# A change to a kernel

A Trainium2 kernel in raw Bass. Each change is traced through the code before it is run; then its result is given, and at the end why.

## The inputs

From the reference program:

~~~python
kernel_name = 'mk_decoder_postln_d1_seqx_r8_0b9aef'
~~~

The reference program's inputs, by name, type and shape:

~~~text
x: float32 [16, 256, 128]
ctx_1024: float32 [16, 1601, 128]
L0_attn_Wr: float32 [128, 128]
L0_attn_Wk: float32 [128, 128]
L0_attn_Wv: float32 [128, 128]
L0_attn_Wo: float32 [128, 128]
L0_attn_decay: float32 [128]
L0_attn_ln_w: float32 [128]
L0_xattn_Wq: float32 [128, 1024]
L0_xattn_bq: float32 [1024]
L0_xattn_Wk: float32 [128, 1024]
L0_xattn_bk: float32 [1024]
L0_xattn_Wv: float32 [128, 1024]
L0_xattn_bv: float32 [1024]
L0_xattn_Wo: float32 [1024, 128]
L0_xattn_bo: float32 [128]
L0_ffn_Wr: float32 [128, 8]
L0_ffn_W1: float32 [8, 128, 512]
L0_ffn_W2: float32 [8, 512, 128]
~~~

## The kernel

This version passes the check below. Parts that the changes do not touch are left out, as marked.

~~~python
from contextlib import ExitStack
import concourse.bass as bass
from concourse import mybir
P = 128
F32 = mybir.dt.float32
F32R = mybir.dt.float32r
I32 = mybir.dt.int32
ALU = mybir.AluOpType
ACT = mybir.ActivationFunctionType
AX = mybir.AxisListType
HELD = 1
class Chain:
    def __init__(self, eng, sem):
        self.eng, self.sem, self.base, self.steps = eng, sem, 0, 0
    def __call__(self, instruction):
        instruction.then_inc(self.sem, 1)
        self.steps += 1
        self.eng.wait_ge(self.sem, self.base + self.steps)
    def enter(self, turn, per_turn):
        self.start = self.base + self.steps
        self.base, self.steps, self.per_turn = self.start + turn * per_turn, 0, per_turn
    def leave(self, turns):
        assert self.steps == self.per_turn, (self.steps, self.per_turn)
        self.base, self.steps = self.start + turns * self.per_turn, 0
def decoder_layer(nc, x, ctx, Wr, Wk, Wv, Wo, decay, ln_w, xWq, xbq, xWk, xbk, xWv, xbv, xWo, xbo,
                  fWr, fW1, fW2, out):
    B, T, D = x.shape
    KEYS = ctx.shape[1]
    AD = xWq.shape[1]
    DH = 64
    H = AD // DH
    NJ = H // 2
    QT = T // P
    KT = -(-KEYS // P)
    KREM = KEYS - (KT - 1) * P
    NT = B * QT
    E = fWr.shape[1]
    F = fW1.shape[2]
    FC = F // P
    CAP = max(-(-B * T // E), 1)
    ST = CAP // P
    SLOTS = E * CAP
    AB = B // 2
    ATILES = 2 * QT
    AN = 2 * T
    SCALE = DH ** -0.5
    NG = NT // 4
    assert D == P and QT == 2 and H == 16 and CAP % P == 0 and B % 2 == 0 and ATILES == 4
    CH = (KEYS - 1) // 4
    assert 4 * CH + 1 == KEYS and CH % 2 == 0
    KEY0 = [0, CH, 2 * CH, 3 * CH]
    WID = [CH, CH, CH + 2, CH + 2]
    KPAD = KEYS + 1
    xe_dram = nc.dram_tensor("slots_in", [SLOTS, D], F32, kind="Internal").ap()
    ye_dram = nc.dram_tensor("slots_out", [SLOTS + 1, D], F32, kind="Internal").ap()
    with ExitStack() as stack:
        def sb(name, shape, dt=F32):
            return stack.enter_context(nc.sbuf_tensor(name, shape, dt))
        def sem(name):
            return stack.enter_context(nc.semaphore(name))
        ps = stack.enter_context(nc.psum_tensor("ps", [P, 8, 512], F32))
        ident = sb("ident", [P, P])
# ... lines 63 to 102 left out
        prob_T = sb("prob_T", [P, 2, KT, T])
# ... lines 104 to 117 left out
        ctx_raw = sb("ctx_raw", [P, KT, P])
        ctx_f = sb("ctx_f", [P, KEYS])
        ctx_hi = sb("ctx_hi", [P, KPAD], F32R)
        ctx_lo = sb("ctx_lo", [P, KPAD], F32R)
        x1T_cur = sb("x1T_cur", [P, T])
        m_cur = sb("m_cur", [P, 2, P])
        qb_cur = sb("qb_cur", [P, 2])
        q_hi = sb("q_hi", [P, 2, T], F32R)
        q_lo = sb("q_lo", [P, 2, T], F32R)
        r_cur = sb("r_cur", [P, QT, 2])
        prob = sb("prob", [P, 2, KT * P])
        v_pair = sb("v_pair", [P, KT, P])
# ... lines 130 to 135 left out
        rspread = sb("rspread", [P, QT, P])
        rdT = sb("rdT", [P, QT, P])
# ... lines 138 to 196 left out
        ctx_in = sem("ctx_in")
        ctx_tr = sem("ctx_tr")
        ctx_hi_ok = sem("ctx_hi_ok")
        ctx_f_ok = sem("ctx_f_ok")
        ctx_lo_ok = sem("ctx_lo_ok")
        x1T_staged = sem("x1T_staged")
        m_staged = sem("m_staged")
        q_ps = sem("q_ps")
        q_hi_ok = sem("q_hi_ok")
        q_lo_ok = sem("q_lo_ok")
# ... lines 207 to 210 left out
        ring_full = sem("ring_full")
        ring_act = sem("ring_act")
        ring_dve = sem("ring_dve")
        rden_ok = sem("rden_ok")
        pv_ok = sem("pv_ok")
        rdT_ok = sem("rdT_ok")
        norm_ok = sem("norm_ok")
        y_ps = sem("y_ps")
        y_read = sem("y_read")
# ... lines 220 to 243 left out
        g_pow = sem("g_pow")
        g_ready = sem("g_ready")
        g_out = sem("g_out")
        V_TILES = [list(range(4 * c, min(4 * c + 4, KT))) for c in range(-(-KT // 4))]
        NC = len(V_TILES)
        assert NC == 4
        CHUNKS = ([("v", 0, 0), ("v", 0, 1)] + [("t", 0, c) for c in range(NC)] +
                  [("v", 0, 2), ("v", 0, 3)] + [("t", u, c) for u in (1, 2, 3) for c in range(NC)])
        OWNER = {}
        for i, (kind, u, c) in enumerate(CHUNKS):
            OWNER[i] = "act" if (kind == "v" and c == 0) or (kind == "t" and c in (0, 2)) else "dve"
        NRING = len(CHUNKS)
        RING_ACT = sum(OWNER[i] == "act" for i in range(NRING))
        RING_DVE = NRING - RING_ACT
        AT = {key: i for i, key in enumerate(CHUNKS)}
        def emptied(i):
            n = sum(OWNER[k] == "act" for k in range(i + 1))
            return n, i + 1 - n
        N_LOADS = 18
        C_IN = ctx.rearrange("b k d -> (b k) d")
        block = stack.enter_context(nc.Block())
        @block.sync
        def _(sp):
            for held in (f_out, g_out,):
                sp.sem_inc(held, HELD)
            def load(dst, src):
                sp.dma_start(dst, src).then_inc(weights_in, 16)
            for m, w in enumerate((Wr, Wk, Wv, Wo)):
                load(w_rows[:, m, :], w)
# ... lines 273 to 283 left out
            load(fwr_sb[:, :], fWr)
            sp.wait_ge(consts_ready, 1)
            for s in range(SLOTS // P):
                sp.dma_start(xe_dram[s * P:(s + 1) * P, :], zeros[:, :]).then_inc(slots_zeroed, 16)
            sp.dma_start(ye_dram[SLOTS:SLOTS + 1, :], zeros[0:1, :]).then_inc(slots_zeroed, 16)
            with sp.Fori(0, AB) as i:
                sp.wait_ge(a_xs_free, i + HELD)
                sp.dma_start(xs[:, :, :], x[bass.ds(i * 2, 2)].rearrange(
                    "b (t p) d -> p (b t) d", p=P)).then_inc(a_x, 16)
            with sp.Fori(0, B) as b:
                sp.wait_ge(ctx_tr, b * NC + HELD)
                rows = C_IN[bass.ds(b * KEYS, KEYS)]
                sp.dma_start(ctx_raw[:, 0:KT - 1, :], C_IN[bass.ds(b * KEYS, (KT - 1) * P)].rearrange(
                    "(t p) d -> p t d", p=P)).then_inc(ctx_in, 16)
                sp.dma_start(ctx_raw[0:KREM, KT - 1, :],
                             C_IN[bass.ds(b * KEYS + (KT - 1) * P, KREM)]).then_inc(ctx_in, 16)
            sp.wait_ge(c_scatter, 16 * NT)
            with sp.Fori(0, E // 2) as i:
                for s in range(2):
                    sp.wait_ge(f_y, i * 2 + HELD)
                    sp.dma_start(xe[:, s, :, :], xe_dram[bass.ds(i * (2 * CAP) + s * CAP, CAP)].rearrange(
                        "(t p) d -> p t d", p=P)).then_inc(f_in[s], 16)
                    sp.dma_start(w1_sb[:, s, :], fW1[bass.ds(i * 2 + s, 1)].rearrange(
                        "o d f -> (o d) f")).then_inc(f_in[s], 16)
                    sp.dma_start(w2_sb[:, s, :, :], fW2[bass.ds(i * 2 + s, 1)].rearrange(
                        "o (c p) d -> p (o c) d", p=P)).then_inc(f_in[s], 16)
                for s in range(2):
                    sp.wait_ge(f_y_sb, i * 2 + s + 1 + HELD)
                    sp.dma_start(ye_dram[bass.ds(i * (2 * CAP) + s * CAP, CAP)].rearrange(
                        "(t p) d -> p t d", p=P), ye[:, s, :, :]).then_inc(f_out, 16)
            with sp.Fori(0, NG) as g:
                sp.wait_ge(g_ready, g + 1)
                sp.dma_start(out[bass.ds(g * 2, 2)].rearrange("b (t p) d -> p (b t) d", p=P),
                             x1s[:, :, :]).then_inc(g_out, 16)
            sp.wait_ge(g_out, 16 * NG + HELD)
        @block.gpsimd
        def _(pool):
# ... lines 321 to 332 left out
            nc.gpsimd.iota(iota8[:, :, :], pattern=[[0, NT], [1, E]], base=0, channel_multiplier=0,
                           allow_small_or_imprecise_dtypes=True).then_inc(masks_ready, 1)
            own(nc.gpsimd.memset(v_pair[:, KT - 1, :], 0.0))
            own(nc.gpsimd.memset(prob[:, 0, :], 0.0))
            nc.gpsimd.memset(prob[:, 1, :], 0.0).then_inc(masks_ready, 1)
            pool.wait_ge(masks_ready, 4)
            def power(dst, src, ready, count, done):
                pool.wait_ge(ready, count)
                nc.gpsimd.tensor_tensor(dst, src, minus_half[:, 0:src.shape[-1]], ALU.pow).then_inc(done, 1)
            with pool.Fori(0, AB) as i:
                power(rms[:, :], ms[:, :], a_var, i * 2 + 1, a_pow)
                power(rstd[:, :], ve[:, :], a_var, i * 2 + 2, a_pow)
                pool.wait_ge(a_x1, i + 1)
                nc.gpsimd.tensor_copy(x_all[:, bass.ds(i * 4, 4), :], x1s[:, :, :]).then_inc(a_x1_kept, 1)
            def stage_tokens(b):
                pool.wait_ge(q_ps, b * NJ + HELD)
                nc.gpsimd.tensor_copy(x1T_cur[:, :], x1T_all[:, bass.ds(b * T, T)]).then_inc(x1T_staged, 1)
            def stage_pair(pair, j):
                pool.wait_ge(consts_ready, 1)
                pool.wait_ge(q_ps, pair + HELD)
                pool.wait_ge(q_hi_ok, pair + HELD)
                pool.wait_ge(q_lo_ok, pair + HELD)
                nc.gpsimd.tensor_copy(m_cur[:, :, :], m_tab[:, bass.ds(j * 2, 2), :]).then_inc(m_staged, 1)
                nc.gpsimd.tensor_copy(qb_cur[:, :], qb_tab[:, bass.ds(j * 2, 2)]).then_inc(m_staged, 1)
            pool.wait_ge(a_x1T_kept, AB + HELD)
            stage_tokens(0)
# ... lines 359 to 368 left out
            with pool.Fori(0, NG) as g:
                pool.wait_ge(x2_ok, B)
                pool.wait_ge(c_tr, g + HELD)
                nc.gpsimd.tensor_copy(hrow[:, :, :], x_all[:, bass.ds(g * 4, 4), :]).then_inc(c_staged, 1)
            pool.wait_ge(slots_zeroed, 16 * (SLOTS // P + 1))
            pool.wait_ge(c_dest, 1)
# ... lines 375 to 386 left out
        def _(act):
# ... lines 388 to 392 left out
            act.wait_ge(setup_tr, 1)
            copy(w_T[:, 0:3, :], ps[:, 0, 0:3 * P].rearrange("p (m n) -> p m n", m=3)).then_inc(setup_ev_act, 1)
            act.wait_ge(setup_tr, 2)
            copy(wq_T[:, :, :], ps[:, 1:3, :].rearrange("p a (b n) -> p (a b) n", n=P)).then_inc(setup_ev_act, 1)
            act.wait_ge(setup_mm, 1)
            nc.scalar.mul(m_tab[:, :, :], ps[:, 0:4, :].rearrange("p a (b n) -> p (a b) n", n=P), SCALE)\
                .then_inc(tables_act, 1)
            with act.Fori(0, AB) as i:
                act.wait_ge(a_xT_ps, i + 1)
                copy(xT[:, :], ps[:, 0, :]).then_inc(a_xT, 1)
                act.wait_ge(a_rkv, i * 3 + 1)
                nc.scalar.activation(th[:, :], ps[:, 1, :], ACT.Tanh, scale=0.5).then_inc(a_gate, 1)
                act.wait_ge(a_rkv, i * 3 + 2)
                copy(ksb[:, :], ps[:, 2, :]).then_inc(a_gate, 1)
                act.wait_ge(a_y, i + 1)
                nc.scalar.activation(ysq[:, :], y[:, :], ACT.Square).then_inc(a_ysq, 1)
                act.wait_ge(a_x1T_ps, i + 1 + HELD)
                copy(x1Ts[:, :], ps[:, 6, :]).then_inc(a_x1T, 1)
                copy(x1T_all[:, bass.ds(i * AN, AN)], ps[:, 6, :]).then_inc(a_x1T_kept, 1)
            def query_high(n_pairs):
                act.wait_ge(q_ps, n_pairs + HELD)
                nc.scalar.activation(q_hi[:, 0, :], ps[:, 7, 0:T], ACT.Identity, bias=qb_cur[:, 0:1])
                nc.scalar.activation(q_hi[:, 1, :], ps[:, 7, T:2 * T], ACT.Identity, bias=qb_cur[:, 1:2])\
                    .then_inc(q_hi_ok, 1)
            act.wait_ge(m_staged, 2)
            query_high(1)
            with act.Fori(0, B) as b:
                for c, tiles in enumerate(V_TILES):
                    n = sum(P if k < KT - 1 else KREM for k in tiles)
                    k0 = tiles[0] * P
                    act.wait_ge(ctx_tr, b * NC + c + 1 + HELD)
                    copy(ctx_hi[:, k0:k0 + n], ps[:, 4 + c % 2, 0:n]).then_inc(ctx_hi_ok, 1)
                    copy(ctx_f[:, k0:k0 + n], ps[:, 4 + c % 2, 0:n]).then_inc(ctx_f_ok, 1)
                with act.Fori(0, NJ) as j:
                    pair = b * NJ + j
                    def ring(key):
                        i = AT[key]
                        if OWNER[i] != "act":
                            return
                        kind, u, c = key
                        act.wait_ge(ring_full, pair * NRING + i + 1)
                        src = ps[:, 4 + i % 2, :].rearrange("p (k n) -> p k n", n=P)
                        tiles = V_TILES[c]
                        if kind == "v":
                            copy(v_pair[:, tiles[0]:tiles[-1] + 1, :], src[:, 0:len(tiles), :])\
                                .then_inc(ring_act, 1)
                        else:
                            copy(prob_T[:, u % 2, tiles[0]:tiles[-1] + 1, u // 2 * P:u // 2 * P + P],
                                 src[:, 0:len(tiles), :]).then_inc(ring_act, 1)
                    def exps(u):
                        act.wait_ge(row_max, pair * 4 + u + 1)
                        bias = nbias[:, u % 2:u % 2 + 1]
                        nc.scalar.activation(prob[:, u % 2, 0:2 * CH].rearrange("p (a k) -> p a k", a=2),
                                             ps[:, 0:2, 0:CH], ACT.Exp, bias=bias,
                                             accum_out=esum[:, u, 0:1]).then_inc(exp_low, 1)
                        nc.scalar.activation(prob[:, u % 2, 2 * CH:3 * CH + 1], ps[:, 2, 0:CH + 1], ACT.Exp,
                                             bias=bias, accum_out=esum[:, u, 1:2]).then_inc(exp_high, 1)
                        nc.scalar.activation(prob[:, u % 2, 3 * CH + 1:KEYS], ps[:, 3, 1:CH + 1], ACT.Exp,
                                             bias=bias, accum_out=esum[:, u, 2:3]).then_inc(exp_high, 1)
                    def spread(qt):
                        act.wait_ge(pv_ok, pair * 2 + qt + 1)
                        copy(rdT[:, qt, :], ps[:, 6 + qt, P:2 * P]).then_inc(rdT_ok, 1)
                    ring(("v", 0, 0))
                    exps(0)
                    for c in range(NC):
                        ring(("t", 0, c))
                    exps(1)
                    for c in range(NC):
                        ring(("t", 1, c))
                    exps(2)
                    for c in range(NC):
                        ring(("t", 2, c))
                    exps(3)
                    act.wait_ge(scores, pair * 8 + 8)
                    act.wait_ge(m_staged, pair * 2 + 4)
                    query_high(pair + 2)
                    spread(0)
                    for c in range(NC):
                        ring(("t", 3, c))
                    spread(1)
            with act.Fori(0, NG) as g:
                act.wait_ge(c_tr, g + 1 + HELD)
                copy(x1Ts[:, :], ps[:, 0, :]).then_inc(c_xT, 1)
            act.wait_ge(c_lm, 1)
            nc.scalar.activation(ex[:, :, :], lm[:, :, :], ACT.Exp).then_inc(c_exp, 1)
            with act.Fori(0, E // 2) as i:
                for s in range(2):
                    act.wait_ge(f_tr, i * 2 + s + 1)
                    copy(xeT[:, s, :], ps[:, 0 + s, 0:CAP]).then_inc(f_xT, 1)
                    for f in range(FC):
                        act.wait_ge(f_h, i * (2 * FC) + s * FC + f + 1)
                        nc.scalar.activation(hT[:, s, f, :], ps[:, 2 + f, 0:CAP], ACT.Relu).then_inc(f_relu, 1)
        @block.vector
        def _(dve):
# ... lines 487 to 539 left out
            def carry_wait():
                v.memset(pad[:, :], 0.0)
            def moments(tiles):
                for t in range(tiles):
                    last = v.bn_stats(stats[:, t, :], hrow[:, t, :])
                own(last)
                carry_wait()
                for t in range(tiles):
                    last = v.bn_aggr(mv[:, t, :], stats[:, t, :])
                own(last)
            flat = lambda a: a[:, :, :].rearrange("p b t -> p (b t)")
            with dve.Fori(0, AB) as i:
# ... lines 552 to 573 left out
                for t in range(4):
                    last = v.tensor_scalar(x1s[:, t, :], hrow[:, t, :], mv[:, t, 0:1], rstd[:, t:t + 1],
                                           ALU.subtract, ALU.mult)
                    last.then_inc(a_x1, 1) if t == 3 else last.then_inc(a_r, 1) if t == 0 else None
                dve.wait_ge(a_r_ps, i + 1)
                v.tensor_tensor(r_all[:, bass.ds(i * 4, 4), :],
# ... lines 580 to 583 left out
            def query_low(n_pairs):
                dve.wait_ge(q_hi_ok, n_pairs + HELD)
                for h in range(2):
                    last = v.scalar_tensor_tensor(q_lo[:, h, :], ps[:, 7, h * T:h * T + T], qb_cur[:, h:h + 1],
                                                  q_hi[:, h, :].bitcast(F32), ALU.add, ALU.subtract)
                last.then_inc(q_lo_ok, 1)
            dve.wait_ge(m_staged, 2)
            query_low(1)
            PAIR_STEPS = 1 + 4 * 2 + 2 * 2
            with dve.Fori(0, B) as b:
                for c, tiles in enumerate(V_TILES):
                    n = sum(P if k < KT - 1 else KREM for k in tiles)
                    k0 = tiles[0] * P
                    dve.wait_ge(ctx_f_ok, b * NC + c + 1)
                    v.tensor_tensor(ctx_lo[:, k0:k0 + n], ctx_f[:, k0:k0 + n],
                                    ctx_hi[:, k0:k0 + n].bitcast(F32), ALU.subtract).then_inc(ctx_lo_ok, 1)
                start = own.base + own.steps
                EPI = 1 + 2 + 1
                with dve.Fori(0, NJ) as j:
                    pair = b * NJ + j
                    own.base, own.steps = start + b * (NJ * PAIR_STEPS + EPI) + j * PAIR_STEPS, 0
                    def ring(key):
                        i = AT[key]
                        if OWNER[i] != "dve":
                            return
                        kind, u, c = key
                        dve.wait_ge(ring_full, pair * NRING + i + 1)
                        src = ps[:, 4 + i % 2, :].rearrange("p (k n) -> p k n", n=P)
                        tiles = V_TILES[c]
                        if kind == "v":
                            rows = KREM if tiles[-1] == KT - 1 else P
                            v.tensor_copy(v_pair[0:rows, tiles[0]:tiles[-1] + 1, :],
                                          src[0:rows, 0:len(tiles), :]).then_inc(ring_dve, 1)
                        else:
                            v.tensor_copy(prob_T[:, u % 2, tiles[0]:tiles[-1] + 1, u // 2 * P:u // 2 * P + P],
                                          src[:, 0:len(tiles), :]).then_inc(ring_dve, 1)
                    def maxima(u):
                        s = u % 2
                        dve.wait_ge(scores, pair * 8 + 2 * u + 1)
                        v.tensor_reduce(mx[:, s, 0:1], ps[:, 0:2, 0:CH], AX.XY, ALU.max)
                        dve.wait_ge(scores, pair * 8 + 2 * u + 2)
                        own(v.tensor_reduce(mx[:, s, 1:2], ps[:, 2:4, 0:CH + 1], AX.XY, ALU.max))
                        own(v.tensor_reduce(nmx[:, s:s + 1], mx[:, s, :], AX.X, ALU.max, negate=True))
                        r = r_cur[:, u // 2, u % 2:u % 2 + 1]
                        v.scalar_tensor_tensor(nbias[:, s:s + 1], nmx[:, s:s + 1], r, r, ALU.subtract,
                                               ALU.add).then_inc(row_max, 1)
                    def row_sums(qt):
                        dve.wait_ge(exp_high, pair * 8 + 4 * qt + 4 + HELD)
                        own(v.tensor_reduce(den[:, 2 * qt:2 * qt + 2], esum[:, 2 * qt:2 * qt + 2, :], AX.X, ALU.add))
                        own(v.reciprocal(rden[:, 2 * qt:2 * qt + 2], den[:, 2 * qt:2 * qt + 2]))
                        v.tensor_copy(rspread[:, qt, :].rearrange("p (h d) -> p h d", h=2),
                                      rden[:, 2 * qt:2 * qt + 2, None].broadcast_to([P, 2, DH])).then_inc(rden_ok, 1)
                    def normalise(qt):
                        dve.wait_ge(rdT_ok, pair * 2 + qt + 1)
                        v.tensor_tensor(heads_T[:, bass.ds(j, 1), qt * P:qt * P + P],
                                        ps[:, 6 + qt, 0:P].rearrange("p (a n) -> p a n", a=1),
                                        rdT[:, qt:qt + 1, :], ALU.mult).then_inc(norm_ok, 1)
                    own(v.tensor_copy(r_cur[:, :, :], r_all[:, bass.ds(b * QT, QT), bass.ds(j * 2, 2)]))
                    maxima(0)
                    ring(("v", 0, 1))
                    maxima(1)
                    for c in range(NC):
                        ring(("t", 0, c))
                    ring(("v", 0, 2))
                    ring(("v", 0, 3))
                    maxima(2)
                    row_sums(0)
                    for c in range(NC):
                        ring(("t", 1, c))
                    maxima(3)
                    for c in range(NC):
                        ring(("t", 2, c))
                    query_low(pair + 2)
                    normalise(0)
                    for c in range(NC):
                        ring(("t", 3, c))
                    row_sums(1)
                    normalise(1)
                assert own.steps == PAIR_STEPS, own.steps
                own.base, own.steps = start + b * (NJ * PAIR_STEPS + EPI) + NJ * PAIR_STEPS, 0
                dve.wait_ge(y_ps, b + 1)
                dve.wait_ge(a_x1_kept, AB + HELD)
                own(v.tensor_tensor(hrow[:, 0:QT, :], ps[:, 6, 0:QT * P].rearrange("p (t n) -> p t n", n=P),
                                    bo_all[:, None, :].broadcast_to([P, QT, P]), ALU.add))
                v.tensor_tensor(hrow[:, 0:QT, :], hrow[:, 0:QT, :], x_all[:, bass.ds(b * QT, QT), :], ALU.add)\
                    .then_inc(y_read, 1)
                dve.wait_ge(y_read, b + 1 + HELD)
                moments(QT)
                v.tensor_scalar(ve[:, 0:QT], mv[:, 0:QT, 1], 1e-5, None, ALU.add).then_inc(b_var, 1)
# ... lines 673 to 677 left out
                carry_wait()
                v.tensor_copy(x_all[:, bass.ds(b * QT, QT), :], hrow[:, 0:QT, :]).then_inc(x2_ok, 1)
                assert own.steps == EPI, own.steps
            own.base, own.steps = start + B * (NJ * PAIR_STEPS + EPI), 0
# ... lines 682 to 745 left out
        def _(pe):
# ... lines 747 to 781 left out
            with pe.Fori(0, AB) as i:
# ... lines 783 to 787 left out
                for m in range(3):
                    mm(ps[:, 1 + m, :], w_T[:, m, :], xT[:, :], start=True, stop=True).then_inc(a_rkv, 1)
                pe.wait_ge(a_y, i + 1)
                for t in range(4):
# ... lines 792 to 804 left out
                for t in range(4):
                    last = mm(ps[:, 7, t * H:t * H + H], x1Ts[:, t * P:t * P + P], kb_tab[:, :], start=True, stop=True)
                last.then_inc(a_r_ps, 1)
            pe.wait_ge(a_r, AB * 3 + HELD)
            pe.wait_ge(a_x1T_kept, AB + HELD)
            def queries():
                for h in range(2):
                    last = mm(ps[:, 7, h * T:h * T + T], m_cur[:, h, :], x1T_cur[:, :], start=True, stop=True)
                last.then_inc(q_ps, 1)
            pe.wait_ge(x1T_staged, 1)
            pe.wait_ge(m_staged, 2)
            queries()
            with pe.Fori(0, B) as b:
                pe.wait_ge(ctx_in, b * 32 + 32)
                pe.wait_ge(ring_act, b * (NJ * RING_ACT) + HELD)
                pe.wait_ge(ring_dve, b * (NJ * RING_DVE) + HELD)
                for c, tiles in enumerate(V_TILES):
                    if c >= 2:
                        pe.wait_ge(ctx_f_ok, b * NC + c - 1)
                    for n, k in enumerate(tiles):
                        rows = P if k < KT - 1 else KREM
                        last = tr(ps[:, 4 + c % 2, n * P:n * P + rows], ctx_raw[0:rows, k, :],
                                  ident[0:rows, 0:rows])
                    last.then_inc(ctx_tr, 1)
                with pe.Fori(0, NJ) as j:
                    pair = b * NJ + j
                    def unit_scores(u):
                        h, q0 = u % 2, u // 2 * P
                        for half in range(2):
                            if half == 0:
                                pe.wait_ge(exp_low, pair * 4 + u + HELD)
                            else:
                                pe.wait_ge(exp_high, pair * 8 + 2 * u + HELD)
                            for c in (2 * half, 2 * half + 1):
                                o = ps[:, c, 0:WID[c]]
                                k0, k1 = KEY0[c], KEY0[c] + WID[c]
                                mm(o, q_hi[:, h, q0:q0 + P], ctx_hi[:, k0:k1], start=True, stop=False)
                                mm(o, q_hi[:, h, q0:q0 + P], ctx_lo[:, k0:k1], start=False, stop=False)
                                last = mm(o, q_lo[:, h, q0:q0 + P], ctx_hi[:, k0:k1], start=False, stop=True)
                            last.then_inc(scores, 1)
                    def ring(key):
                        i = AT[key]
                        kind, u, c = key
                        na, nd = emptied(i - 2) if i >= 2 else emptied(NRING + i - 2)
                        turn = pair * NRING
                        if i >= 2:
                            if OWNER[i - 2] == "act":
                                pe.wait_ge(ring_act, pair * RING_ACT + na + HELD)
                            else:
                                pe.wait_ge(ring_dve, pair * RING_DVE + nd + HELD)
                        else:
                            pe.wait_ge(ring_act, pair * RING_ACT + HELD)
                            pe.wait_ge(ring_dve, pair * RING_DVE + HELD)
                        bank = 4 + i % 2
                        for n, k in enumerate(V_TILES[c]):
                            if kind == "v":
                                rows = P if k < KT - 1 else KREM
                                last = mm(ps[0:rows, bank, n * P:n * P + P], ctx_f[:, k * P:k * P + rows],
                                          wv_rows[:, bass.ds(j * P, P)], start=True, stop=True)
                            else:
                                last = tr(ps[:, bank, n * P:n * P + P], prob[:, u % 2, k * P:k * P + P], ident[:, :])
                        last.then_inc(ring_full, 1)
                    def transposed(u):
                        for c in range(NC):
                            if c == 0:
                                pe.wait_ge(exp_low, pair * 4 + u + 1 + HELD)
                            if c == 1:
                                pe.wait_ge(exp_high, pair * 8 + 2 * u + 2 + HELD)
                            ring(("t", u, c))
                    def values(qt, last_chunk):
                        na, nd = emptied(AT[last_chunk])
                        pe.wait_ge(ring_act, pair * RING_ACT + na + HELD)
                        pe.wait_ge(ring_dve, pair * RING_DVE + nd + HELD)
                        bank = 6 + qt
                        for k in range(KT):
                            for h in range(2):
                                mm(ps[h * DH:h * DH + DH, bank, 0:P], v_pair[:, k, h * DH:h * DH + DH],
                                   prob_T[:, h, k, qt * P:qt * P + P], start=(k == 0), stop=(k == KT - 1))
                        pe.wait_ge(rden_ok, pair * 2 + qt + 1)
                        tr(ps[:, bank, P:2 * P], rspread[:, qt, :], ident[:, :]).then_inc(pv_ok, 1)
                    pe.wait_ge(ctx_f_ok, b * NC + NC)
                    pe.wait_ge(ctx_lo_ok, b * NC + NC)
                    pe.wait_ge(q_lo_ok, pair + 1 + HELD)
                    unit_scores(0)
                    ring(("v", 0, 0))
                    ring(("v", 0, 1))
                    unit_scores(1)
                    transposed(0)
                    ring(("v", 0, 2))
                    ring(("v", 0, 3))
                    unit_scores(2)
                    transposed(1)
                    pe.wait_ge(m_staged, pair * 2 + 4)
                    pe.wait_ge(norm_ok, pair * 2 + HELD)
                    queries()
                    unit_scores(3)
                    transposed(2)
                    pe.wait_ge(y_read, b + HELD)
                    values(0, ("t", 1, NC - 1))
                    transposed(3)
                    pe.wait_ge(q_lo_ok, pair + 2 + HELD)
                    values(1, ("t", 3, NC - 1))
                pe.wait_ge(norm_ok, b * (2 * NJ) + 2 * NJ + HELD)
                for qt in range(QT):
                    for jj in range(NJ):
                        last = mm(ps[:, 6, qt * P:qt * P + P], heads_T[:, jj, qt * P:qt * P + P],
                                  wo_rows[:, jj, :], start=(jj == 0), stop=(jj == NJ - 1))
                last.then_inc(y_ps, 1)
            pe.wait_ge(y_read, B + HELD)
            pe.wait_ge(q_lo_ok, B * NJ + 1 + HELD)
            with pe.Fori(0, NG) as g:
                pe.wait_ge(c_staged, g + 1)
# ... lines 917 to 925 left out
            hot = rk[:, :, :].rearrange("p t e -> p (t e)")
            mm(ps[:, 0, 0:NT * E], tri[:, :], hot, start=True, stop=True).then_inc(c_rank_ps, 1)
            mm(ps[:, 1, 0:NT * E], ones[:, :], hot, start=True, stop=True).then_inc(c_rank_ps, 1)
            pe.wait_ge(c_dest, 1)
            with pe.Fori(0, E // 2) as i:
# ... lines 931 to 947 left out
_INS = ['x', 'ctx_1024', 'L0_attn_Wr', 'L0_attn_Wk', 'L0_attn_Wv', 'L0_attn_Wo', 'L0_attn_decay', 'L0_attn_ln_w',
        'L0_xattn_Wq', 'L0_xattn_bq', 'L0_xattn_Wk', 'L0_xattn_bk', 'L0_xattn_Wv', 'L0_xattn_bv', 'L0_xattn_Wo',
        'L0_xattn_bo', 'L0_ffn_Wr', 'L0_ffn_W1', 'L0_ffn_W2']
def kernel(**inputs):
# ... lines 952 to 957 left out
    for name in _INS:
        a = _np.ascontiguousarray(inputs[name])
        arrays[f"in_{name}_dram"] = a
        args.append(nc.dram_tensor(f"in_{name}_dram", a.shape, _mybir.dt.from_np(a.dtype), kind="ExternalInput").ap())
    shape = inputs["x"].shape
    args.append(nc.dram_tensor("out_0_dram", shape, _mybir.dt.float32, kind="ExternalOutput").ap())
# ... lines 964 to 967 left out
~~~

## The check

Each version is built for the chip and then run in the instruction-level simulator with its race detector on. The run must end, and the outputs must be finite and agree with the reference within bounds. A version can fail by a data race, a semaphore race, a deadlock, NaN or inf, wrong values, a read of memory that it has not written, or a refusal by the build. The simulator fills memory that was never written with NaN and refuses most reads of bytes that still belong to an earlier tile.

## Change 1, to the kernel above

~~~diff
--- before.py
+++ after.py
@@ -244,22 +244,27 @@
         g_pow = sem("g_pow")
         g_ready = sem("g_ready")
         g_out = sem("g_out")
-        V_TILES = [list(range(4 * c, min(4 * c + 4, KT))) for c in range(-(-KT // 4))]
-        NC = len(V_TILES)
+        RING = (4, 5, 7)
+        NRB = len(RING)
+        K_CHUNKS = [list(range(4 * c, min(4 * c + 4, KT))) for c in range(-(-KT // 4))]
+        NC = len(K_CHUNKS)
         assert NC == 4
-        CHUNKS = ([("v", 0, 0), ("v", 0, 1)] + [("t", 0, c) for c in range(NC)] +
-                  [("v", 0, 2), ("v", 0, 3)] + [("t", u, c) for u in (1, 2, 3) for c in range(NC)])
-        OWNER = {}
-        for i, (kind, u, c) in enumerate(CHUNKS):
-            OWNER[i] = "act" if (kind == "v" and c == 0) or (kind == "t" and c in (0, 2)) else "dve"
+        CHUNKS = ([("v", 0, 0), ("v", 0, 1), ("v", 0, 2)] + [("t", 0, c) for c in range(NC)] + [("v", 0, 3)] +
+                  [("t", u, c) for u in (1, 2) for c in range(NC)] + [("q", 0, 0)] +
+                  [("t", 3, c) for c in range(NC)])
         NRING = len(CHUNKS)
-        RING_ACT = sum(OWNER[i] == "act" for i in range(NRING))
-        RING_DVE = NRING - RING_ACT
+        assert NRING % NRB == 0
         AT = {key: i for i, key in enumerate(CHUNKS)}
+        OWNER = ["both" if kind == "q" else "act" if (kind == "v" and c == 0) or (kind == "t" and c < 2) else "dve"
+                 for kind, u, c in CHUNKS]
+        RING_ACT = OWNER.count("act")
+        RING_DVE = OWNER.count("dve")
+        RING_FULL = RING_ACT + RING_DVE
+        def filled(i):
+            return i + 1 - OWNER[:i + 1].count("both")
+        QBANK = RING[AT[("q", 0, 0)] % NRB]
         def emptied(i):
-            n = sum(OWNER[k] == "act" for k in range(i + 1))
-            return n, i + 1 - n
-        N_LOADS = 18
+            return OWNER[:i + 1].count("act"), OWNER[:i + 1].count("dve")
         C_IN = ctx.rearrange("b k d -> (b k) d")
         block = stack.enter_context(nc.Block())
         @block.sync
@@ -290,13 +295,17 @@
                 sp.wait_ge(a_xs_free, i + HELD)
                 sp.dma_start(xs[:, :, :], x[bass.ds(i * 2, 2)].rearrange(
                     "b (t p) d -> p (b t) d", p=P)).then_inc(a_x, 16)
-            with sp.Fori(0, B) as b:
-                sp.wait_ge(ctx_tr, b * NC + HELD)
-                rows = C_IN[bass.ds(b * KEYS, KEYS)]
+            def load_context(b):
                 sp.dma_start(ctx_raw[:, 0:KT - 1, :], C_IN[bass.ds(b * KEYS, (KT - 1) * P)].rearrange(
                     "(t p) d -> p t d", p=P)).then_inc(ctx_in, 16)
                 sp.dma_start(ctx_raw[0:KREM, KT - 1, :],
                              C_IN[bass.ds(b * KEYS + (KT - 1) * P, KREM)]).then_inc(ctx_in, 16)
+            load_context(0)
+            with sp.Fori(1, B) as b:
+                sp.wait_ge(ctx_tr, b * NC + HELD)
+                load_context(b)
+            sp.wait_ge(ctx_tr, B * NC + HELD)
+            load_context(0)
             sp.wait_ge(c_scatter, 16 * NT)
             with sp.Fori(0, E // 2) as i:
                 for s in range(2):
@@ -411,18 +420,19 @@
                 copy(x1T_all[:, bass.ds(i * AN, AN)], ps[:, 6, :]).then_inc(a_x1T_kept, 1)
             def query_high(n_pairs):
                 act.wait_ge(q_ps, n_pairs + HELD)
-                nc.scalar.activation(q_hi[:, 0, :], ps[:, 7, 0:T], ACT.Identity, bias=qb_cur[:, 0:1])
-                nc.scalar.activation(q_hi[:, 1, :], ps[:, 7, T:2 * T], ACT.Identity, bias=qb_cur[:, 1:2])\
+                nc.scalar.activation(q_hi[:, 0, :], ps[:, QBANK, 0:T], ACT.Identity, bias=qb_cur[:, 0:1])
+                nc.scalar.activation(q_hi[:, 1, :], ps[:, QBANK, T:2 * T], ACT.Identity, bias=qb_cur[:, 1:2])\
                     .then_inc(q_hi_ok, 1)
             act.wait_ge(m_staged, 2)
             query_high(1)
-            with act.Fori(0, B) as b:
-                for c, tiles in enumerate(V_TILES):
+            def context_high(n_batches):
+                for c, tiles in enumerate(K_CHUNKS):
                     n = sum(P if k < KT - 1 else KREM for k in tiles)
                     k0 = tiles[0] * P
-                    act.wait_ge(ctx_tr, b * NC + c + 1 + HELD)
-                    copy(ctx_hi[:, k0:k0 + n], ps[:, 4 + c % 2, 0:n]).then_inc(ctx_hi_ok, 1)
-                    copy(ctx_f[:, k0:k0 + n], ps[:, 4 + c % 2, 0:n]).then_inc(ctx_f_ok, 1)
+                    act.wait_ge(ctx_tr, n_batches * NC + c + 1 + HELD)
+                    copy(ctx_hi[:, k0:k0 + n], ps[:, RING[c % NRB], 0:n]).then_inc(ctx_hi_ok, 1)
+            context_high(0)
+            with act.Fori(0, B) as b:
                 with act.Fori(0, NJ) as j:
                     pair = b * NJ + j
                     def ring(key):
@@ -430,9 +440,9 @@
                         if OWNER[i] != "act":
                             return
                         kind, u, c = key
-                        act.wait_ge(ring_full, pair * NRING + i + 1)
-                        src = ps[:, 4 + i % 2, :].rearrange("p (k n) -> p k n", n=P)
-                        tiles = V_TILES[c]
+                        act.wait_ge(ring_full, pair * RING_FULL + filled(i))
+                        src = ps[:, RING[i % NRB], :].rearrange("p (k n) -> p k n", n=P)
+                        tiles = K_CHUNKS[c]
                         if kind == "v":
                             copy(v_pair[:, tiles[0]:tiles[-1] + 1, :], src[:, 0:len(tiles), :])\
                                 .then_inc(ring_act, 1)
@@ -451,7 +461,7 @@
                                              bias=bias, accum_out=esum[:, u, 2:3]).then_inc(exp_high, 1)
                     def spread(qt):
                         act.wait_ge(pv_ok, pair * 2 + qt + 1)
-                        copy(rdT[:, qt, :], ps[:, 6 + qt, P:2 * P]).then_inc(rdT_ok, 1)
+                        copy(rdT[:, qt, :], ps[:, 6, 2 * qt * P + P:2 * qt * P + 2 * P]).then_inc(rdT_ok, 1)
                     ring(("v", 0, 0))
                     exps(0)
                     for c in range(NC):
@@ -470,6 +480,7 @@
                     for c in range(NC):
                         ring(("t", 3, c))
                     spread(1)
+                context_high(b + 1)
             with act.Fori(0, NG) as g:
                 act.wait_ge(c_tr, g + 1 + HELD)
                 copy(x1Ts[:, :], ps[:, 0, :]).then_inc(c_xT, 1)
@@ -584,19 +595,23 @@
             def query_low(n_pairs):
                 dve.wait_ge(q_hi_ok, n_pairs + HELD)
                 for h in range(2):
-                    last = v.scalar_tensor_tensor(q_lo[:, h, :], ps[:, 7, h * T:h * T + T], qb_cur[:, h:h + 1],
+                    last = v.scalar_tensor_tensor(q_lo[:, h, :], ps[:, QBANK, h * T:h * T + T], qb_cur[:, h:h + 1],
                                                   q_hi[:, h, :].bitcast(F32), ALU.add, ALU.subtract)
                 last.then_inc(q_lo_ok, 1)
             dve.wait_ge(m_staged, 2)
             query_low(1)
             PAIR_STEPS = 1 + 4 * 2 + 2 * 2
-            with dve.Fori(0, B) as b:
-                for c, tiles in enumerate(V_TILES):
+            def context_low(n_batches):
+                for c, tiles in enumerate(K_CHUNKS):
                     n = sum(P if k < KT - 1 else KREM for k in tiles)
                     k0 = tiles[0] * P
-                    dve.wait_ge(ctx_f_ok, b * NC + c + 1)
+                    dve.wait_ge(ctx_hi_ok, n_batches * NC + c + 1)
+                    v.tensor_copy(ctx_f[:, k0:k0 + n], ps[:, RING[c % NRB], 0:n]).then_inc(ctx_f_ok, 1)
+                    dve.wait_ge(ctx_f_ok, n_batches * NC + c + 1)
                     v.tensor_tensor(ctx_lo[:, k0:k0 + n], ctx_f[:, k0:k0 + n],
                                     ctx_hi[:, k0:k0 + n].bitcast(F32), ALU.subtract).then_inc(ctx_lo_ok, 1)
+            context_low(0)
+            with dve.Fori(0, B) as b:
                 start = own.base + own.steps
                 EPI = 1 + 2 + 1
                 with dve.Fori(0, NJ) as j:
@@ -607,9 +622,9 @@
                         if OWNER[i] != "dve":
                             return
                         kind, u, c = key
-                        dve.wait_ge(ring_full, pair * NRING + i + 1)
-                        src = ps[:, 4 + i % 2, :].rearrange("p (k n) -> p k n", n=P)
-                        tiles = V_TILES[c]
+                        dve.wait_ge(ring_full, pair * RING_FULL + filled(i))
+                        src = ps[:, RING[i % NRB], :].rearrange("p (k n) -> p k n", n=P)
+                        tiles = K_CHUNKS[c]
                         if kind == "v":
                             rows = KREM if tiles[-1] == KT - 1 else P
                             v.tensor_copy(v_pair[0:rows, tiles[0]:tiles[-1] + 1, :],
@@ -636,15 +651,15 @@
                     def normalise(qt):
                         dve.wait_ge(rdT_ok, pair * 2 + qt + 1)
                         v.tensor_tensor(heads_T[:, bass.ds(j, 1), qt * P:qt * P + P],
-                                        ps[:, 6 + qt, 0:P].rearrange("p (a n) -> p a n", a=1),
+                                        ps[:, 6, 2 * qt * P:2 * qt * P + P].rearrange("p (a n) -> p a n", a=1),
                                         rdT[:, qt:qt + 1, :], ALU.mult).then_inc(norm_ok, 1)
                     own(v.tensor_copy(r_cur[:, :, :], r_all[:, bass.ds(b * QT, QT), bass.ds(j * 2, 2)]))
                     maxima(0)
                     ring(("v", 0, 1))
+                    ring(("v", 0, 2))
                     maxima(1)
                     for c in range(NC):
                         ring(("t", 0, c))
-                    ring(("v", 0, 2))
                     ring(("v", 0, 3))
                     maxima(2)
                     row_sums(0)
@@ -653,14 +668,15 @@
                     maxima(3)
                     for c in range(NC):
                         ring(("t", 2, c))
+                    row_sums(1)
                     query_low(pair + 2)
                     normalise(0)
                     for c in range(NC):
                         ring(("t", 3, c))
-                    row_sums(1)
                     normalise(1)
                 assert own.steps == PAIR_STEPS, own.steps
                 own.base, own.steps = start + b * (NJ * PAIR_STEPS + EPI) + NJ * PAIR_STEPS, 0
+                context_low(b + 1)
                 dve.wait_ge(y_ps, b + 1)
                 dve.wait_ge(a_x1_kept, AB + HELD)
                 own(v.tensor_tensor(hrow[:, 0:QT, :], ps[:, 6, 0:QT * P].rearrange("p (t n) -> p t n", n=P),
@@ -809,23 +825,25 @@
             pe.wait_ge(a_x1T_kept, AB + HELD)
             def queries():
                 for h in range(2):
-                    last = mm(ps[:, 7, h * T:h * T + T], m_cur[:, h, :], x1T_cur[:, :], start=True, stop=True)
+                    last = mm(ps[:, QBANK, h * T:h * T + T], m_cur[:, h, :], x1T_cur[:, :], start=True, stop=True)
                 last.then_inc(q_ps, 1)
             pe.wait_ge(x1T_staged, 1)
             pe.wait_ge(m_staged, 2)
             queries()
-            with pe.Fori(0, B) as b:
-                pe.wait_ge(ctx_in, b * 32 + 32)
-                pe.wait_ge(ring_act, b * (NJ * RING_ACT) + HELD)
-                pe.wait_ge(ring_dve, b * (NJ * RING_DVE) + HELD)
-                for c, tiles in enumerate(V_TILES):
-                    if c >= 2:
-                        pe.wait_ge(ctx_f_ok, b * NC + c - 1)
+            def context(n_batches):
+                pe.wait_ge(ctx_in, n_batches * 32 + 32)
+                for c, tiles in enumerate(K_CHUNKS):
+                    if c >= NRB:
+                        pe.wait_ge(ctx_f_ok, n_batches * NC + c - NRB + 1)
                     for n, k in enumerate(tiles):
                         rows = P if k < KT - 1 else KREM
-                        last = tr(ps[:, 4 + c % 2, n * P:n * P + rows], ctx_raw[0:rows, k, :],
+                        last = tr(ps[:, RING[c % NRB], n * P:n * P + rows], ctx_raw[0:rows, k, :],
                                   ident[0:rows, 0:rows])
                     last.then_inc(ctx_tr, 1)
+            pe.wait_ge(q_lo_ok, 1 + HELD)
+            context(0)
+            EARLY = 4
+            with pe.Fori(0, B) as b:
                 with pe.Fori(0, NJ) as j:
                     pair = b * NJ + j
                     def unit_scores(u):
@@ -845,18 +863,20 @@
                     def ring(key):
                         i = AT[key]
                         kind, u, c = key
-                        na, nd = emptied(i - 2) if i >= 2 else emptied(NRING + i - 2)
-                        turn = pair * NRING
-                        if i >= 2:
-                            if OWNER[i - 2] == "act":
+                        if i >= NRB:
+                            na, nd = emptied(i - NRB)
+                            if OWNER[i - NRB] == "act":
                                 pe.wait_ge(ring_act, pair * RING_ACT + na + HELD)
+                            elif OWNER[i - NRB] == "dve":
+                                pe.wait_ge(ring_dve, pair * RING_DVE + nd + HELD)
                             else:
-                                pe.wait_ge(ring_dve, pair * RING_DVE + nd + HELD)
-                        else:
-                            pe.wait_ge(ring_act, pair * RING_ACT + HELD)
-                            pe.wait_ge(ring_dve, pair * RING_DVE + HELD)
-                        bank = 4 + i % 2
-                        for n, k in enumerate(V_TILES[c]):
+                                pe.wait_ge(q_lo_ok, pair + 2 + HELD)
+                        if kind == "q":
+                            pe.wait_ge(m_staged, pair * 2 + 4)
+                            queries()
+                            return
+                        bank = RING[i % NRB]
+                        for n, k in enumerate(K_CHUNKS[c]):
                             if kind == "v":
                                 rows = P if k < KT - 1 else KREM
                                 last = mm(ps[0:rows, bank, n * P:n * P + P], ctx_f[:, k * P:k * P + rows],
@@ -871,39 +891,44 @@
                             if c == 1:
                                 pe.wait_ge(exp_high, pair * 8 + 2 * u + 2 + HELD)
                             ring(("t", u, c))
-                    def values(qt, last_chunk):
-                        na, nd = emptied(AT[last_chunk])
+                    def values(qt, k_tiles):
+                        col = 2 * qt * P
+                        for k in k_tiles:
+                            for h in range(2):
+                                mm(ps[h * DH:h * DH + DH, 6, col:col + P], v_pair[:, k, h * DH:h * DH + DH],
+                                   prob_T[:, h, k, qt * P:qt * P + P], start=(k == 0), stop=(k == KT - 1))
+                        if k_tiles[-1] == KT - 1:
+                            pe.wait_ge(rden_ok, pair * 2 + qt + 1)
+                            tr(ps[:, 6, col + P:col + 2 * P], rspread[:, qt, :], ident[:, :]).then_inc(pv_ok, 1)
+                    def all_emptied(key):
+                        na, nd = emptied(AT[key])
                         pe.wait_ge(ring_act, pair * RING_ACT + na + HELD)
                         pe.wait_ge(ring_dve, pair * RING_DVE + nd + HELD)
-                        bank = 6 + qt
-                        for k in range(KT):
-                            for h in range(2):
-                                mm(ps[h * DH:h * DH + DH, bank, 0:P], v_pair[:, k, h * DH:h * DH + DH],
-                                   prob_T[:, h, k, qt * P:qt * P + P], start=(k == 0), stop=(k == KT - 1))
-                        pe.wait_ge(rden_ok, pair * 2 + qt + 1)
-                        tr(ps[:, bank, P:2 * P], rspread[:, qt, :], ident[:, :]).then_inc(pv_ok, 1)
                     pe.wait_ge(ctx_f_ok, b * NC + NC)
                     pe.wait_ge(ctx_lo_ok, b * NC + NC)
                     pe.wait_ge(q_lo_ok, pair + 1 + HELD)
                     unit_scores(0)
-                    ring(("v", 0, 0))
-                    ring(("v", 0, 1))
+                    for c in range(3):
+                        ring(("v", 0, c))
                     unit_scores(1)
                     transposed(0)
-                    ring(("v", 0, 2))
                     ring(("v", 0, 3))
                     unit_scores(2)
                     transposed(1)
-                    pe.wait_ge(m_staged, pair * 2 + 4)
+                    all_emptied(("t", 1, NC - 1))
                     pe.wait_ge(norm_ok, pair * 2 + HELD)
-                    queries()
+                    pe.wait_ge(y_read, b + HELD)
+                    values(0, range(0, EARLY))
                     unit_scores(3)
                     transposed(2)
-                    pe.wait_ge(y_read, b + HELD)
-                    values(0, ("t", 1, NC - 1))
+                    ring(("q", 0, 0))
+                    values(0, range(EARLY, KT))
                     transposed(3)
+                    all_emptied(("t", 3, NC - 1))
                     pe.wait_ge(q_lo_ok, pair + 2 + HELD)
-                    values(1, ("t", 3, NC - 1))
+                    pe.wait_ge(norm_ok, pair * 2 + 1 + HELD)
+                    values(1, range(KT))
+                context(b + 1)
                 pe.wait_ge(norm_ok, b * (2 * NJ) + 2 * NJ + HELD)
                 for qt in range(QT):
                     for jj in range(NJ):
~~~

### Trace

1. Hunks in diff order.
   - Tables: `RING = (4, 5, 7)`, `K_CHUNKS`, a 21-entry `CHUNKS` with a "q" entry, `OWNER`, `filled`, `QBANK`, `emptied`. `N_LOADS` goes.
   - SP: `load_context(0)` is peeled, the loop runs 1..B-1, and one further load follows. Touches `ctx_raw`, `ctx_in`, `ctx_tr`.
   - ACT: queries are read from `QBANK`; `context_high` drops the `ctx_f` copy; ring counts change; `spread` reads bank 6 at column 128 or 384.
   - DVE: `query_low` reads `QBANK`; `context_low` makes `ctx_f`; `normalise` reads bank 6; v2 and `row_sums(1)` move earlier.
   - PE: `context` is hoisted; the ring has three banks; queries sit in the ring; `values` is split with `EARLY = 4`; there are new `norm_ok` waits.

2. Table numbers. `NC == 4` gives KT 13 to 16. Indices: v0-v2 = 0-2, t0 = 3-6, v3 = 7, t1 = 8-11, t2 = 12-15, q = 16, t3 = 17-20. NRING = 21 and 21 % 3 = 0, and each pair starts at bank 4. QBANK = RING[16 % 3] = 5. ACT owns v0 and t c0,c1: 1 + 8 = 9. DVE owns 3 + 8 = 11. RING_FULL = 20. q returns before `last.then_inc(ring_full, 1)`, and `filled(17)` = 17, the 17th increment. The last is `filled(20)` = 20. The counts agree.

3. Are ring slots refilled too early? Index 3 (bank 4) waits for 0, `ring_act` 1. Index 4 waits for v1, `ring_dve` 1. Index 5 (bank 7) waits for v2, `ring_dve` 2. Index 7 waits for 4, ACT. Index 16 (bank 5) waits for 13, t2 c1, ACT. Index 19 takes the else branch, `q_lo_ok, pair + 2 + HELD`; `query_low(pair + 2)` itself waits `q_hi_ok`, so both readers of bank 5 are done. Each owner empties in index order: DVE runs v1, v2, t0 c2, c3, v3, t1 and so on. Indices 0-2 have no wait, so the previous pair must cover them: `all_emptied(("t", 3, NC - 1))` waits for ACT 9 and DVE 11 per pair. Across a batch, `ctx_f_ok, b * NC + NC` covers the context contents of the three banks.

4. Can the new order deadlock? DVE runs maxima(0), v1, v2, maxima(1), while PE issues v0, v1, v2, scores(1). v1 and v2 need no slot, so this proceeds. PE t0 c2 needs v2 emptied, which DVE does before maxima(1). v3 needs t0 c1 emptied by ACT, before exps(1). For `values(0, range(0, EARLY))` PE needs t1 emptied by both; DVE reaches t1 after `row_sums(0)`, which needs exps(1), and those scores were already issued. scores(3) follows. ACT then does t2 c0, c1 before exps(3), and PE issues t2 next. q needs `m_staged`, then ACT `query_high`; scores 8 is already issued. DVE's `row_sums(1)` needs exps(3), which waits for maxima(3), earlier on DVE. `values(0, range(EARLY, KT))` posts `pv_ok` before `transposed(3)`, and ACT's `spread(0)` stands before t3. No cycle.

5. Does the split accumulation survive in bank 6? k = 0 sets `start` for h = 0 (partitions 0-63) and h = 1 (64-127), different quadrants. Between k = 3 and k = 4 PE writes banks 0-3, 4, 5 and 7 only. The Trainium skill says a first matmul clears bits over its own bank and quadrants, so the open sums in bank 6 stay. The transpose into columns 128-255 follows the stop; values(1) uses 256-383. If KT is 13, the parts are k 0-3 and 4-12, each k once.

6. Bank 6 collisions? The Trainium skill says two engines in one bank and quadrant collide even at other columns. ACT `spread(0)` and DVE `normalise(0)` read bank 6. values(1) waits `norm_ok, pair * 2 + 1 + HELD`, posted after normalise(0), which waited `rdT_ok`. The next pair's values(0) waits both norms and `y_read`. The y product waits all 2 * NJ norms of the batch. normalise(1) follows spread(1) through `rdT_ok`. PE is excluded during each read.

7. Context trips. n = 0: `q_lo_ok, 1 + HELD` releases bank 5 from the first queries; the existing `a_r` wait precedes bank 7's reuse. c = 3 goes to bank 4 and waits `ctx_f_ok` 1. DVE waits `ctx_hi_ok` before reading the bank, so ACT and DVE do not collide. `ctx_lo` waits `ctx_f_ok` on its own engine. n = 1: SP waits `ctx_tr` 4 + HELD, loads, and `ctx_in` reaches 64. PE transposes after the batch's last scores and v matmuls, so the `ctx_tr` waiters overwrite `ctx_hi`, `ctx_f` and `ctx_lo` after their last PE reads. n = B: SP waits B * NC + HELD and reloads batch 0, so `ctx_in` reaches 32(B+1), exactly what `context(B)` waits for. Its results are unused, and DVE finishes those copies before the `y_read` that PE awaits before the gate phase.

8. Was `ctx_hi_ok` raised by HELD somewhere? The printed old code has no HELD wait on it; the engine prologues are left out and cannot decide this here. `N_LOADS` also has no printed use; hidden use is undecided, though it goes together with the unused `rows` and `turn`.

9. Other reused buffers. exps(2) overwrites `prob[:, 0]`, read by t0: it awaits maxima(2), after DVE's t0 c3, the last t0 transpose in PE order. exps(3) is likewise behind t1 c3, and the next exps(0) and exps(1) behind t2 and t3. `prob_T` columns 128-255 are written during values(0), which reads 0-127: disjoint. `v_pair` is rewritten only after a later `ring_full`; the Trainium skill says matmuls complete in program order.

10. Does moving `row_sums(1)` break counts or data? It still takes 2 own steps, so PAIR_STEPS = 13 holds. `rden_ok` still rises by qt 0, then 1. `rspread[:, 1]` was last read before the previous normalise(1), earlier on DVE. `esum` for a next pair is written only after the next maxima, behind `row_sums(1)`. Both buffers close.

11. Operand legality: the new `tensor_copy` from PSUM into fp32 `ctx_f` runs on VectorE, which may read PSUM, and at most 512 columns fit one bank. No SBUF tensor grows.

12. Weighing: no printed fault was found. The riskiest new access is values(1) sharing bank 6 with the reads of the first half; it closes by `pe.wait_ge(norm_ok, pair * 2 + 1 + HELD)`. The residue is a hidden use of `N_LOADS` or a held `ctx_hi_ok`. The forecast is a pass.

Verdict before the run: it passes the check (chance of passing: 85 in 100).

### Result

The version passed the check.

## Why change 1 passed

A near version deadlocked:

~~~text
DeadlockException: Deadlock detected!
simulate(): machine quiescent with 7 timeline(s) still parked — deadlock:
  Core 0: PE waits for DVE, DVE waits for PE.
  The program has branches, so an instruction said to be still to come may never run.
  Core 0: PE is stuck at I-1948 (EventSemaphore, just before kernel.py:895): ring_dve (Sem148) is 11 and must be >= 12. DVE I-1103 (TensorCopy, kernel.py:627) adds 1 on each pass of its loop, and DVE is stuck in that loop at I-1230; 10 more instructions would add to it.
[cut]
~~~

From that version to this one:

~~~diff
--- before.py
+++ after.py
@@ -260,4 +260,7 @@
         RING_ACT = OWNER.count("act")
         RING_DVE = OWNER.count("dve")
+        RING_FULL = RING_ACT + RING_DVE
+        def filled(i):
+            return i + 1 - OWNER[:i + 1].count("both")
         QBANK = RING[AT[("q", 0, 0)] % NRB]
         def emptied(i):
@@ -438,5 +441,5 @@
                             return
                         kind, u, c = key
-                        act.wait_ge(ring_full, pair * NRING + i + 1)
+                        act.wait_ge(ring_full, pair * RING_FULL + filled(i))
                         src = ps[:, RING[i % NRB], :].rearrange("p (k n) -> p k n", n=P)
                         tiles = K_CHUNKS[c]
@@ -620,5 +623,5 @@
                             return
                         kind, u, c = key
-                        dve.wait_ge(ring_full, pair * NRING + i + 1)
+                        dve.wait_ge(ring_full, pair * RING_FULL + filled(i))
                         src = ps[:, RING[i % NRB], :].rearrange("p (k n) -> p k n", n=P)
                         tiles = K_CHUNKS[c]
~~~

Not every ring entry raises `ring_full`. In PE's `ring`, the "q" entry runs `queries()` and returns before `last.then_inc(ring_full, 1)`, so the 21 entries of `CHUNKS` give 20 increments per pair. The evacuators must count without it: `pair * RING_FULL + filled(i)` gives 17 for index 17 and 20 for index 20. This rule comes from the code.

The near version waited for `pair * NRING + i + 1`. In pair 0, DVE's last chunk, `("t", 3, 3)` at index 20, then needs 21 while PE has raised 20. DVE has emptied 10 of its 11 chunks, and with `HELD` `ring_dve` stands at 11. PE's `all_emptied(("t", 3, NC - 1))` needs 11 + 1 = 12. The message gives exactly "11 and must be >= 12" and names PE and DVE as waiting on each other. The DVE wait itself is cut from the message, so I-1230 being that `ring_full` wait is likely. Indices 17 to 19 each waited one fill late but were met by 18, 19 and 20. ACT's last ring chunk is index 18, so its ring waits in pair 0 could be met.

Otherwise the two-stage use of bank 6 holds by `pe.wait_ge(norm_ok, pair * 2 + 1 + HELD)`. A version without that line was not run.

On a chip. No chip run of this version is shown, and a pass in the simulator leaves that open.

The trace in hindsight. The forecast was right. Step 2 decided it: it saw that q returns before the `ring_full` increment and matched 20 increments against `filled(20)` = 20, the very count the near version missed. One detail of step 1 is off: only one `norm_ok` wait on PE is new, `pair * 2 + 1 + HELD`; the others stood there before. Step 4's order of fills and evacuations agrees with the code, and step 6 closes bank 6 through the norm and `rdT_ok` waits. Step 8 left two doubts on unprinted lines. The pass settles that no hidden line needs `N_LOADS`, and that in the simulator the `ctx_hi_ok` waits hold as written. Step 7's handover of bank 7 through `a_r` also rests partly on left-out lines.

To carry over. When an entry that signals elsewhere is placed in a shared ring, recount the increments of the ring's semaphore per turn and check both the per-turn base and the offset of each entry behind it against that count, through the last entry.
